# A change to a kernel

A Trainium2 kernel in raw Bass. Each change is traced through the code before it is run; then its result is given, and at the end why.

## The inputs

From the reference program:

~~~python
kernel_name = 'mk_flamingo_gated_d1_seqx_r8_882a5d'
~~~

The reference program's inputs, by name, type and shape:

~~~text
x: float32 [32, 128, 128]
ctx_768: float32 [32, 77, 96]
mask_BxS_bf1: bool [32, 128]
mask_BxS2_bf1: bool [32, 77]
g_xattn: float32 [1]
g_ffn: float32 [1]
L0_xattn_Wq: float32 [128, 128]
L0_xattn_Wk: float32 [96, 128]
L0_xattn_Wv: float32 [96, 128]
L0_xattn_W_film_in: float32 [128, 256]
L0_xattn_b_film_in: float32 [256]
L0_xattn_W_film_out: float32 [128, 256]
L0_xattn_b_film_out: float32 [256]
L0_xattn_g_norm_in: float32 [128]
L0_xattn_b_norm_in: float32 [128]
L0_xattn_g_norm_out: float32 [128]
L0_xattn_b_norm_out: float32 [128]
L0_xattn_g_ffn: float32 [128]
L0_xattn_b_ffn: float32 [128]
L0_xattn_W1: float32 [128, 512]
L0_xattn_b1: float32 [512]
L0_xattn_W2: float32 [512, 128]
L0_xattn_b2: float32 [128]
L0_xattn_log_dt: float32 [128]
L0_xattn_A_re: float32 [128, 64]
L0_xattn_A_im: float32 [128, 64]
L0_xattn_C_re: float32 [128, 64]
L0_xattn_C_im: float32 [128, 64]
L0_xattn_D_skip: float32 [128]
L0_xattn_mod_gate: float32 []
L0_ffn_router_w: float32 [8, 128]
L0_ffn_w1: float32 [8, 512, 128]
L0_ffn_b1: float32 [8, 512]
L0_ffn_w2: float32 [8, 128, 512]
L0_ffn_b2: float32 [8, 128]
~~~

## The kernel

This version passes the check below. Parts that the changes do not touch are left out, as marked.

~~~python
from contextlib import ExitStack
import concourse.bass as bass
from concourse import mybir
F32 = mybir.dt.float32
F16 = mybir.dt.float16
BF16 = mybir.dt.bfloat16
I32 = mybir.dt.int32
U32 = mybir.dt.uint32
U8 = mybir.dt.uint8
ALU = mybir.AluOpType
ACT = mybir.ActivationFunctionType
AX = mybir.AxisListType
B, T, D = 32, 128, 128
G, DV = 77, 96
H, DH = 4, 32
# ... lines 16 to 19 left out
GROUP = 4
# ... lines 21 to 23 left out
ROUNDS = 4
# ... lines 25 to 27 left out
PICKED = -3e38
# ... lines 29 to 40 left out
def wait(eng, sem, i, per, k):
    v = count(i, per, k)
    if isinstance(v, int) and v <= 0:
        return
    eng.wait_ge(sem, v)
def build(nc, t, out):
    with ExitStack() as ctx:
        def sb(name, shape, dt=F32):
            return ctx.enter_context(nc.sbuf_tensor(name, shape, dt))
# ... lines 50 to 52 left out
        XL = sb("XL", [128, B, D])
# ... lines 54 to 62 left out
        Wq = sb("Wq", [D, D])
        Wk = sb("Wk", [DV, D])
        Wv = sb("Wv", [DV, D])
        WF = sb("WF", [D, 4 * D])
        film_row = sb("film_row", [33, 2, 4 * D], F16)
        part_ones = sb("part_ones", [33, T], F16)
        ones_bf = sb("ones_bf", [128, T], BF16)
        row_params = sb("row_params", [128, 4 * D + 3])
        g_in, b_in, g_out, b_out = (row_params[:, k * D:(k + 1) * D] for k in range(4))
        mod = row_params[:, 4 * D:4 * D + 1]
        gates = row_params[:, 4 * D + 1:4 * D + 3]
        text_mask = sb("text_mask", [128, B], U8)
        text_w = sb("text_w", [128, B])
        ctx_mask = sb("ctx_mask", [128, B * G], U8)
        W1 = sb("W1", [D, HID])
        W2 = sb("W2", [128, CH, D])
        b1 = sb("b1", [128, CH])
        b2row = sb("b2row", [1, D])
        g_ffn = sb("g_ffn", [D, 1])
        b_ffn = sb("b_ffn", [D, 1])
        RW = sb("RW", [D, E])
        E1b = sb("E1b", [128, E, CH])
        late_rows = sb("late_rows", [128, E, D])
        film_bias = late_rows[0:33, 0:4, :].rearrange("p e d -> p (e d)")
        FI = late_rows[:, :, :].rearrange("p e d -> p (e d)").rearrange("p (j d) -> p j d", j=GROUP)
        E2b = late_rows[0:33, :, :]
        ident = sb("ident", [128, 128])
        anti = sb("anti", [128, 128])
        ones = sb("ones", [128, 128])
        mhalf = sb("mhalf", [128, GROUP])
        eps = sb("eps", [128, GROUP])
        idle = sb("idle", [1, 1])
        idle_pool = sb("idle_pool", [128, 1])
        taken = 0
        def scratch(width):
            nonlocal taken
            taken += width
            assert taken <= B * D
            return Y[:, :, :].rearrange("p b d -> p (b d)")[:, taken - width:taken]
        ctx_T = sb("ctx_T", [DV, GG])
        stats = sb("stats", [128, GROUP, 6])
        mv = sb("mv", [128, GROUP, 2])
        rs = sb("rs", [128, 8, GROUP])
        xl = sb("xl", [128, GROUP, D])
        xlT = sb("xlT", [128, GT])
        QT = sb("QT", [128, GT])
        KT = sb("KT", [128, GG])
        V = sb("V", [G, GROUP, D])
        V_next = sb("V_next", [G, GROUP, D])
        bias_rows = sb("bias_rows", [128, GG], BF16)
        S = scratch(H * GROUP * G).rearrange("p (h j g) -> p h j g", h=H, j=GROUP)
        left = [scratch(GROUP * G).rearrange("p (j g) -> p j g", j=GROUP),
                sb("left_odd", [128, GROUP, G])]
        top = sb("top", [128, ROUNDS, GROUP, 8])
        neg_max = sb("neg_max", [128, H, GROUP])
        P = scratch(H * GROUP * G).rearrange("p (h j g) -> p h j g", h=H, j=GROUP)
        A = scratch(H * GROUP * G).rearrange("p (h j g) -> p h j g", h=H, j=GROUP)
        total = sb("total", [128, H, GROUP])
        share = sb("share", [128, H, GROUP])
        AT = sb("AT", [G, GT])
        CT = sb("CT", [128, GT])
        tmp = sb("tmp", [128, GROUP, D])
        kg = {}
        at = 0
        for name in ("are", "aim", "cre", "cim", "ldt", "dt", "re", "tu", "th", "s2", "c2", "t0", "t1", "t2",
                     "em", "q", "nr", "ni", "xr", "xi", "P", "Q"):
            kg[name] = TOEP[:, at:at + D]
            at += D
        for name, w in (("mag", NL), ("sa", NL), ("ta", NL), ("tb", LO), ("sb", LO), ("U", LO), ("u2", LO)):
            kg[name] = TOEP[:, at:at + D * w].rearrange("p (d l) -> p d l", l=w)
            at += D * w
        assert at <= D * T
        steps_i = sb("steps_i", [128, NL], I32)
        steps = sb("steps", [128, NL])
        quarter = sb("quarter", [128, 2])
        sign2 = sb("sign2", [128, 1])
        minus1 = sb("minus1", [128, D])
        kern = kg["ta"].rearrange("p d l -> p (d l)")[:, 0:32 * HI]
        kern16 = kg["tb"].rearrange("p d l -> p (d l)").bitcast(F16).rearrange("p (k n) -> p k n", k=4)[:, 0:2, :]
        dskip = sb("dskip", [128, 32])
        dskip_up = sb("dskip_up", [128, 32])
        zero = sb("zero", [128, 128])
        kpad = nc.dram_tensor("kpad", [2, D, 2 * T], F16, kind="Internal")
# ... lines 146 to 156 stand in the diff
            if not isinstance(i, int):
                nc.vector.memset(idle[:, :], 0.0)
        def apart_pool(i):
            if not isinstance(i, int):
                nc.gpsimd.tensor_tensor(idle_pool[:, :], mhalf[:, 0:1], mhalf[:, 0:1], ALU.add)
        PER = dict(stats=GROUP, rstd=8, norm=GROUP, pool=7, tr=1, trev=1, bias=1, qkv=3, qkvev=3, scores=H,
                   S=H, neg=H, exp=H * GROUP, sel=H, sum=H,
                   share=2, weights=1, attnT=1, attnTev=1, cT=1, cTev=1, film=GROUP, fo=GROUP, xin=2, fi=GROUP)
        def mean_var(eng, src, mvt, signal):
            for j in range(GROUP):
                nc.vector.bn_stats(stats[:, j, :], src(j)).then_inc(st.bn_done, 1)
            for j in range(GROUP):
                eng.wait_ge(st.bn_done, j + 1)
                nc.vector.bn_aggr(mvt[:, j, :], stats[:, j, :]).then_inc(signal, 1)
            eng.sem_clear(st.bn_done)
        def stats_a(eng, i):
            wait(eng, st.x_loaded, i, 16, 16)
            wait(eng, st.norm_a, i, GROUP, 0)
            wait(eng, st.rstd_a, i, 8, 0)
            apart(eng, i)
            mean_var(eng, lambda j: X[:, bass.ds(i * GROUP + j, 1), :], mv, st.stats_a)
        def rstd_a(eng, i):
            wait(eng, st.stats_a, i, PER["stats"], GROUP)
            wait(eng, st.norm_a, i, GROUP, 0)
            wait(eng, st.pool_a, i, PER["pool"], 0)
            mean, var = mv[:, :, 0], mv[:, :, 1]
            ve, r, nmr, vr, r2 = (rs[:, k, :] for k in range(5))
            k = 0
            def step(ins):
                nonlocal k
                k += 1
                ins.then_inc(st.rstd_a, 1)
            def last():
                wait(eng, st.rstd_a, i, 8, k)
            step(nc.gpsimd.tensor_tensor(ve, var, eps[:, :], ALU.add))
            last()
            step(nc.gpsimd.tensor_tensor(r, ve, mhalf[:, :], ALU.pow))
            last()
            step(nc.gpsimd.tensor_tensor(nmr, mean, r, ALU.mult))
            last()
            step(nc.gpsimd.tensor_tensor(nmr, nmr, minus1[:, 0:GROUP], ALU.mult))
            step(nc.gpsimd.tensor_tensor(vr, var, r, ALU.mult))
            last()
            step(nc.gpsimd.tensor_tensor(vr, vr, r, ALU.mult))
            last()
            step(nc.gpsimd.tensor_tensor(vr, vr, eps[:, :], ALU.add))
            last()
            step(nc.gpsimd.tensor_tensor(r2, vr, mhalf[:, :], ALU.pow))
        def norm_a(eng, i):
            wait(eng, st.rstd_a, i, 8, 4)
            wait(eng, st.pool_a, i, PER["pool"], 0)
            wait(eng, st.tr_a, i, 1, 0)
# ... lines 209 to 218 stand in the diff
            wait(eng, st.pool_a, i, PER["pool"], 1 + GROUP)
            nc.gpsimd.tensor_tensor(tmp[:, :, :], tmp[:, :, :], g_in[:, :].unsqueeze(1).to_broadcast([128, GROUP, D]),
                                    ALU.mult).then_inc(st.pool_a, 1)
            wait(eng, st.pool_a, i, PER["pool"], 2 + GROUP)
            nc.gpsimd.tensor_tensor(XIN[:, sl(i), :], tmp[:, :, :],
                                    b_in[:, :].unsqueeze(1).to_broadcast([128, GROUP, D]),
                                    ALU.add).then_inc(st.pool_a, 1)
        def bias_a(eng, i):
            wait(eng, st.scores, i, H, 0)
            nc.vector.tensor_scalar(bias_rows[0:97, :], ctx_mask[0:97, bass.ds(i * GG, GG)], -MASKED, MASKED,
                                    ALU.mult, ALU.add).then_inc(st.bias_ready, 1)
        def tr_a(eng, i):
            wait(eng, st.norm_a, i, GROUP, GROUP)
            wait(eng, st.fo, i - 2, GROUP, 0)
            wait(eng, st.qkvev, i, 3, 0)
            for j in range(GROUP):
                last = nc.tensor.transpose(PS[:, 0, j * T:(j + 1) * T], xl[:, j, :], ident[:, :])
            last.then_inc(st.tr_a, 1)
        def trev_a(eng, i):
            wait(eng, st.tr_a, i, 1, 1)
            wait(eng, st.qkv, i, 3, 0)
            nc.scalar.activation(xlT[:, :], PS[:, 0, :], ACT.Copy).then_inc(st.trev_a, 1)
        def qkv_a(eng, i):
            wait(eng, st.trev_a, i, 1, 1)
            wait(eng, st.ctx_loaded, i, 16, 16)
            nc.tensor.matmul(PS[:, 1, :], Wq[:, :], xlT[:, :], start=True, stop=True).then_inc(st.qkv, 1)
            nc.tensor.matmul(PS[:, 2, 0:GG], Wk[:, :], ctx_T[:, :], start=True, stop=True).then_inc(st.qkv, 1)
            for j in range(GROUP):
                last = nc.tensor.matmul(PS[0:G, 0, j * D:(j + 1) * D], ctx_T[:, j * G:(j + 1) * G], Wv[:, :],
                                        start=True, stop=True)
            last.then_inc(st.qkv, 1)
        def qkvev_a(eng, i):
            wait(eng, st.scores, i, H, 0)
            wait(eng, st.qkv, i, 3, 1)
            nc.scalar.activation(QT[:, :], PS[:, 1, :], ACT.Copy).then_inc(st.qkvev, 1)
            wait(eng, st.qkv, i, 3, 2)
            nc.scalar.activation(KT[:, :], PS[:, 2, 0:GG], ACT.Copy).then_inc(st.qkvev, 1)
        def vev_a(eng, i):
            wait(eng, st.qkv, i, 3, 3)
            wait(eng, st.v_moved, i, 1, 0)
            nc.scalar.activation(V_next[:, :, :].rearrange("g j d -> g (j d)"), PS[0:G, 0, :],
                                 ACT.Copy).then_inc(st.qkvev, 1)
        def v_a(eng, i):
            wait(eng, st.cT, i, 1, 0)
            wait(eng, st.qkvev, i, 3, 3)
            nc.gpsimd.tensor_tensor(V[:, :, :], V_next[:, :, :],
                                    ones[0:G, :].unsqueeze(1).to_broadcast([G, GROUP, D]), ALU.mult).then_inc(st.v_moved, 1)
        def scores_a(eng, i, h):
            if h == 0:
                wait(eng, st.qkvev, i, 3, 2)
                wait(eng, st.bias_ready, i, 1, 1)
            wait(eng, st.S_ready, i, H, h + 1 - H)
            r = slice(h * DH, (h + 1) * DH)
            o = slice(h * DH, h * DH + 1)
            nc.tensor.matmul(PS[:, 4 + h, 0:GG], ones_bf[o, :], bias_rows[o, :], start=True, stop=False)
            for j in range(GROUP):
                last = nc.tensor.matmul(PS[:, 4 + h, j * G:(j + 1) * G], QT[r, j * T:(j + 1) * T],
                                        KT[r, j * G:(j + 1) * G], start=False, stop=j == GROUP - 1)
            last.then_inc(st.scores, 1)
        def s_a(eng, i, h):
            wait(eng, st.scores, i, H, h + 1)
            wait(eng, st.sel_done, i, H, h + 1 - H)
            wait(eng, st.exp_done, i, PER["exp"], (h + 1) * GROUP - PER["exp"])
            nc.scalar.activation(S[:, h, :, :].rearrange("p j g -> p (j g)"), PS[:, 4 + h, 0:GG], ACT.Copy,
                                 scale=SCALE).then_inc(st.S_ready, 1)
# ... lines 284 to 322 stand in the diff
            for j in range(GROUP):
                nc.scalar.activation(P[:, h, j, :], S[:, h, j, :], ACT.Exp,
                                     bias=neg_max[:, h, j:j + 1]).then_inc(st.exp_done, 1)
        def share_a(eng, i):
            wait(eng, st.sum_done, i, H, H)
            wait(eng, st.weights, i, 1, 0)
            nc.vector.reciprocal(share[:, :, :], total[:, :, :]).then_inc(st.share_done, 1)
            wait(eng, st.share_done, i, 2, 1)
            nc.vector.tensor_tensor(share[:, :, :], share[:, :, :],
                                    text_w[:, sl(i)].unsqueeze(1).to_broadcast([128, H, GROUP]),
                                    ALU.mult).then_inc(st.share_done, 1)
        def weights_a(eng, i):
            wait(eng, st.share_done, i, 2, 2)
            wait(eng, st.attnT, i, 1, 0)
            nc.gpsimd.tensor_tensor(A[:, :, :, :].rearrange("p h j g -> p (h j) g"),
                                    P[:, :, :, :].rearrange("p h j g -> p (h j) g"),
                                    share[:, :, :].rearrange("p h j -> p (h j)").unsqueeze(2)
                                    .to_broadcast([128, H * GROUP, G]), ALU.mult).then_inc(st.weights, 1)
        def attnT_a(eng, i):
            wait(eng, st.weights, i, 1, 1)
            wait(eng, st.fo, i, GROUP, 0)
            for j in range(GROUP):
                for h in range(H):
                    last = nc.tensor.matmul(PS[0:G, 3, j * T:(j + 1) * T], A[:, h, j, :], ident[:, :],
                                            start=h == 0, stop=h == H - 1)
            last.then_inc(st.attnT, 1)
        def attnTev_a(eng, i):
            wait(eng, st.attnT, i, 1, 1)
            wait(eng, st.cT, i, 1, 0)
            nc.scalar.activation(AT[:, :], PS[0:G, 3, :], ACT.Copy).then_inc(st.attnTev, 1)
        def cT_a(eng, i):
            wait(eng, st.attnTev, i, 1, 1)
            wait(eng, st.v_moved, i, 1, 1)
            for j in range(GROUP):
                last = nc.tensor.matmul(PS[:, 3, j * T:(j + 1) * T], V[:, j, :], AT[:, j * T:(j + 1) * T],
                                        start=True, stop=True)
            last.then_inc(st.cT, 1)
        def cTev_a(eng, i):
            wait(eng, st.cT, i, 1, 1)
            wait(eng, st.film, i, GROUP, 0)
            nc.scalar.activation(CT[:, :], PS[:, 3, :], ACT.Copy).then_inc(st.cTev, 1)
        bank_of = (1, 2, 0, 3)
        def film_a(eng, i):
            wait(eng, st.cTev, i, 1, 1)
            last = min(i + 2, N - 1) if isinstance(i, int) else i + 2
            wait(eng, st.qkvev, last, 3, 3)
            for j in range(GROUP):
                nc.tensor.matmul(PS[:, bank_of[j], :], part_ones[:, :], film_row[:, 0, :], start=True, stop=False)
                nc.tensor.matmul(PS[:, bank_of[j], :], CT[:, j * T:(j + 1) * T], WF[:, :], start=False,
                                 stop=True).then_inc(st.film, 1)
        def fo_a(eng, i, js):
            wait(eng, st.xin, i, PER["xin"], 0)
            for j in js:
                wait(eng, st.film, i, GROUP, j + 1)
                nc.scalar.activation(FI[:, j, :], PS[:, bank_of[j], 0:2 * D], ACT.Copy).then_inc(st.fi, 1)
                nc.scalar.activation(FO[:, bass.ds(i * GROUP + j, 1), :], PS[:, bank_of[j], 2 * D:],
                                     ACT.Copy).then_inc(st.fo, 1)
        def xin_a(eng, i):
            wait(eng, st.pool_a, i, PER["pool"], 3 + GROUP)
            wait(eng, st.fi, i, GROUP, GROUP)
            apart_pool(i)
            z = XIN[:, sl(i), :]
            nc.gpsimd.tensor_tensor(z, z, FI[:, :, 0:D], ALU.mult).then_inc(st.xin, 1)
            wait(eng, st.xin, i, PER["xin"], 1)
            apart_pool(i)
# ... lines 388 to 408 stand in the diff
                norm_a(eng, i + 1)
            exp_a(eng, i, 0)
            s_a(eng, i, 3)
            if has_prev:
                attnTev_a(eng, i - 1)
            if has_next:
                trev_a(eng, i + 1)
            exp_a(eng, i, 1)
            if has_prev:
                cTev_a(eng, i - 1)
            if has_next:
                qkvev_a(eng, i + 1)
                vev_a(eng, i + 1)
                s_a(eng, i + 1, 0)
            exp_a(eng, i, 2)
            if has_next:
                s_a(eng, i + 1, 1)
            if has_prev:
                fo_a(eng, i - 1, (0, 1))
            exp_a(eng, i, 3)
            if has_prev:
                fo_a(eng, i - 1, (2, 3))
            if has_next:
                s_a(eng, i + 1, 2)
        def pe_a(eng, i, has_prev, has_next):
            if has_prev:
                attnT_a(eng, i - 1)
            if has_next:
                tr_a(eng, i + 1)
            if has_prev:
                cT_a(eng, i - 1)
            if has_next:
# ... lines 441 to 445 left out
            if has_next:
                scores_a(eng, i + 1, 2)
                scores_a(eng, i + 1, 3)
        def steps_of(eng, body, between=(), first=2, last=1):
            for i in range(first):
                body(eng, i, i > 0, True)
                if i < len(between):
                    between[i]()
            with eng.Fori(first, N - last) as i:
                body(eng, i, True, True)
            for i in range(N - last, N):
                body(eng, i, True, i < N - 1)
# ... lines 458 to 478 left out
        hs, hT, x2n, x3T = tmp, xlT, xl, QT
# ... lines 480 to 490 left out
        def norm_stats(eng, i, src, mvt, signal):
            apart(eng, i)
            mean_var(eng, src, mvt, signal)
        def norm_factors(eng, i, mvt, rst, have, signal, used):
            wait(eng, have, i, GROUP, GROUP)
            wait(eng, used, i, GROUP, 0)
            nc.gpsimd.tensor_tensor(rst[:, 0, :], mvt[:, :, 1], eps[:, :], ALU.add).then_inc(signal, 1)
            wait(eng, signal, i, 4, 1)
            nc.gpsimd.tensor_tensor(rst[:, 1, :], rst[:, 0, :], mhalf[:, :], ALU.pow).then_inc(signal, 1)
            wait(eng, signal, i, 4, 2)
            nc.gpsimd.tensor_tensor(rst[:, 2, :], mvt[:, :, 0], rst[:, 1, :], ALU.mult).then_inc(signal, 1)
            wait(eng, signal, i, 4, 3)
            nc.gpsimd.tensor_tensor(rst[:, 2, :], rst[:, 2, :], minus1[:, 0:GROUP], ALU.mult).then_inc(signal, 1)
        def normalise(eng, i, dst, src, rst, have, signal):
            wait(eng, have, i, 4, 4)
            for j in range(GROUP):
                nc.scalar.activation(dst(j), src(j), ACT.Identity, bias=rst[:, 2, j:j + 1],
                                     scale=rst[:, 1, j:j + 1]).then_inc(signal, 1)
        def row(arr, i, j):
            return arr[:, bass.ds(i * GROUP + j, 1), :]
        def xt_b(eng, i):
            y = Y[:, sl(i), :]
            if isinstance(i, int) and i == 0:
                eng.wait_ge(st.y_ready, 8)
            nc.vector.tensor_tensor(y, y, FO[:, sl(i), 0:D], ALU.mult).then_inc(st2.xt, 1)
            wait(eng, st2.xt, i, 3, 1)
            nc.vector.tensor_tensor(y, y, FO[:, sl(i), D:2 * D], ALU.add).then_inc(st2.xt, 1)
            wait(eng, st2.xt, i, 3, 2)
            nc.vector.tensor_tensor(y, y, XL[:, sl(i), :], ALU.add).then_inc(st2.xt, 1)
# ... lines 520 to 555 left out
        def xt2_b(eng, i):
            wait(eng, st2.down, i, 1, 1)
            wait(eng, st2.n1, i, GROUP, GROUP)
            y = Y[:, sl(i), :]
            nc.vector.tensor_tensor(y, y, PS[:, 5, :].rearrange("p (j d) -> p j d", j=GROUP),
                                    ALU.add).then_inc(st2.xt2, 1)
# ... lines 562 to 567 left out
        def xb_b(eng, i):
            nc.gpsimd.tensor_tensor(X[:, sl(i), :], X[:, sl(i), :],
                                    b_out[:, :].unsqueeze(1).to_broadcast([128, GROUP, D]), ALU.add).then_inc(st2.xb, 1)
        def x1_b(eng, i):
# ... lines 572 to 576 left out
            nc.vector.tensor_tensor(X[:, sl(i), :], X[:, sl(i), :], x2n[:, :, :], ALU.add).then_inc(st2.x1, 1)
# ... lines 578 to 608 left out
        def logit_b(eng, i):
            wait(eng, st2.route, i, 1, 1)
            nc.vector.tensor_copy(logits[:, sl(i), :], PS[:, 7, 0:GROUP * E].rearrange("p (j e) -> p j e", e=E)
# ... lines 612 to 614 left out
        def has_after(i):
            return not isinstance(i, int) or i + 2 < N
        def dve_b(eng, i, has_prev, has_next):
            if has_after(i):
# ... lines 619 to 626 left out
        def pool_b(eng, i, has_prev, has_next):
            if has_after(i):
# ... lines 629 to 633 left out
        def act_b(eng, i, has_prev, has_next):
            if has_next:
# ... lines 636 to 641 left out
            if has_next:
# ... lines 643 to 645 left out
        def pe_b(eng, i, has_prev, has_next):
            up_b(eng, i)
            if has_next:
# ... lines 649 to 661 left out
        hids = XL[:, :, :].rearrange("p b d -> p (b d)").bitcast(F16).rearrange("p (s k c t) -> p s k c t", s=2, k=2, c=CH)
# ... lines 663 to 676 left out
        def gating_dve(eng):
# ... lines 678 to 695 left out
            link(nc.vector.tensor_reduce(gw[:, 2, :], gx[:, 1, :, :], AX.X, ALU.add))
            link(nc.vector.scalar_tensor_tensor(out=gw[:, 3, :], in0=gw[:, 2, :], scalar=1e-9, in1=gw[:, 1, :],
                                                op0=ALU.mult, op1=ALU.add))
            link(nc.vector.tensor_scalar(gw[:, 3, :], gw[:, 3, :], 1.0, None, ALU.add))
# ... lines 700 to 703 left out
            for k in range(2):
                link(nc.vector.tensor_tensor(gx[:, k, :, :], ids, i8f[:, :, k:k + 1].to_broadcast([128, B, E]),
                                             ALU.is_equal))
                link(nc.vector.tensor_tensor(gx[:, k, :, :], gx[:, k, :, :],
                                             gw[:, 4 + k, :].unsqueeze(2).to_broadcast([128, B, E]), ALU.mult))
            link(nc.vector.tensor_tensor(gate[:, :, :], gx[:, 0, :, :], gx[:, 1, :, :], ALU.add))
# ... lines 710 to 753 left out
        def acc_dve(eng, i, e):
            wait(eng, st3.edown, i, E, e + 1)
            wait(eng, st3.eacc, i, GROUP * E, GROUP * e)
            for j in range(GROUP):
                x = X[:, bass.ds(i * GROUP + j, 1), :]
                nc.vector.scalar_tensor_tensor(out=x, in0=PS[:, 4 + e % 2, j * D:(j + 1) * D].unsqueeze(1),
                                               scalar=gate[:, bass.ds(i * GROUP + j, 1), e], in1=x,
                                               op0=ALU.mult, op1=ALU.add).then_inc(st3.eacc, 1)
        def following(i, e, has_next):
            if e + 1 < E:
                return i, e + 1
            return (i + 1, 0) if has_next else None
        def pe_c(eng, i, has_prev, has_next):
            for e in range(E):
                if not has_prev and e == 0:
                    continue
                after = following(i, e, has_next)
# ... lines 771 to 773 left out
        def dve_c(eng, i, has_prev, has_next):
            for e in range(E):
                after = following(i, e, has_next)
# ... lines 777 to 779 left out
        def act_c(eng, i, has_prev, has_next):
# ... lines 781 to 794 left out
        def split_dve(eng, k):
            src, dst = ((E1, E1s), (E2, E2s_flat))[k]
# ... lines 797 to 807 left out
            nc.vector.scalar_tensor_tensor(out=dst[:, 1, :, :], in0=src, scalar=W_UP, in1=dst[:, 0, :, :],
# ... lines 809 to 814 left out
        def _(sp):
            def load(i):
                wait(sp, st.x_loaded, i, 16, 0)
                sp.dma_start(X[:, sl(i), :], t["x"][:, sl(i), :]).then_inc(st.x_loaded, 16)
# ... lines 819 to 821 left out
            for src, dst in ((t["Wq"], Wq[:, :]), (t["Wk"], Wk[:, :]), (t["Wv"], Wv[:, :])):
                sp.dma_start(dst, src).then_inc(st.loads_first, 16)
            sp.wait_ge(st.masks_clear, 1)
            for h in range(H):
# ... lines 826 to 857 left out
            with sp.Fori(0, N) as i:
                wait(sp, st3.eacc, i, GROUP * E, GROUP * E)
                sp.dma_start(out[:, sl(i), :], X[:, sl(i), :]).then_inc(st3.stored, 16)
            sp.wait_ge(st3.stored, 16 * N)
        @block.gpsimd
        def _(pool):
            nc.gpsimd.memset(ident[:, :], 0.0).then_inc(st.consts, 1)
            nc.gpsimd.memset(ones[:, :], 1.0).then_inc(st.consts, 1)
            nc.gpsimd.memset(mhalf[:, :], -0.5).then_inc(st.consts, 1)
# ... lines 867 to 895 left out
            ts("em", "em", 2.0, ALU.mult)
            pool.wait_ge(st.kg_act, 4)
            tt("q", "s2", "s2", ALU.mult)
            ts("q", "q", 2.0, ALU.mult)
            ts("t0", "q", -1.0, ALU.mult, 1.0, ALU.add)
            tt("t0", "em", "t0", ALU.mult)
            tt("nr", "t0", "q", ALU.subtract)
            tt("t1", "s2", "c2", ALU.mult)
            ts("t0", "em", 1.0, ALU.add, 2.0, ALU.mult)
            tt("ni", "t0", "t1", ALU.mult)
            tt("t0", "cre", "nr", ALU.mult)
            tt("t1", "cim", "ni", ALU.mult)
            tt("xr", "t0", "t1", ALU.subtract)
            tt("t0", "cre", "ni", ALU.mult)
            tt("t1", "cim", "nr", ALU.mult)
            tt("xi", "t0", "t1", ALU.add)
            tt("t0", "xr", "are", ALU.mult)
            tt("t1", "xi", "aim", ALU.mult)
            tt("t0", "t0", "t1", ALU.add)
            tt("t0", "t0", "t2", ALU.mult)
            link(nc.gpsimd.tensor_scalar(kg["P"], kg["t0"], sign2[:, :], None, ALU.mult))
            tt("t0", "xi", "are", ALU.mult)
            tt("t1", "xr", "aim", ALU.mult)
            tt("t0", "t0", "t1", ALU.subtract)
            tt("t0", "t0", "t2", ALU.mult)
            ts("Q", "t0", -2.0, ALU.mult)
            assert n == KG_POOL, n
            pool.wait_ge(st.kg_mag, NL)
            pool.wait_ge(st.kg_act, 6)
# ... lines 925 to 930 stand in the diff
                pool.wait_ge(st.kern_out, 5)
                k0 = kern.rearrange("a (d b) -> a d b", b=HI)[:, :, 0]
                nc.gpsimd.tensor_tensor(k0, k0, dskip_up[:, :], ALU.add).then_inc(st.kern_skip, 1)
                pool.wait_ge(st.kern_skip, 1)
                nc.gpsimd.tensor_copy(kern16[:, 0, :], kern).then_inc(st.kern_split, 1)
# ... lines 936 to 942 stand in the diff
            pool.wait_ge(st2.prep_pool, 3)
            steps_of(pool, pool_b, first=3, last=2)
            norm_factors(pool, N - 1, mv3, rs3, st2.s3, st2.r3, st2.n3)
        @block.scalar
        def _(act):
            act.dma_start(TOEP[:, 0:4 * D], t["AC"]).then_inc(st.loads_kernel, 16)
            act.dma_start(kg["ldt"], t["ldt"].to_broadcast([128, D])).then_inc(st.loads_kernel, 16)
            act.dma_start(row_params[:, :], t["row_params"].to_broadcast([128, 4 * D + 3])).then_inc(st.loads_first, 16)
            act.wait_ge(st.masks_clear, 2)
            for q in range(4):
                act.dma_start(dskip[32 * q:32 * q + 1, :], t["dskip"][:, 32 * q:32 * q + 32]).then_inc(st.loads_skip, 16)
            act.wait_ge(st.loads_kernel, 16 * 2)
            nc.scalar.activation(kg["dt"], kg["ldt"], ACT.Exp).then_inc(st.kg_act, 1)
            act.dma_start(W1[:, :], t["W1"]).then_inc(st.loads_mlp, 16)
            act.dma_start(W2[:, :, :], t["W2"]).then_inc(st.loads_mlp, 16)
            act.dma_start(b1[:, :], t["b1"]).then_inc(st.loads_mlp, 16)
            act.dma_start(b2row[:, :], t["b2"]).then_inc(st.loads_mlp, 16)
            act.dma_start(g_ffn[:, :], t["g_ffn"]).then_inc(st.loads_mlp, 16)
            act.dma_start(b_ffn[:, :], t["b_ffn"]).then_inc(st.loads_mlp, 16)
            act.dma_start(RW[:, :], t["RW"]).then_inc(st.loads_mlp, 16)
            act.dma_start(E1b[:, :, :], t["E1b"]).then_inc(st.loads_mlp, 16)
            act.wait_ge(st.kg_chain, 1)
            nc.scalar.activation(kg["th"], kg["re"], ACT.Tanh, scale=0.5).then_inc(st.kg_act, 1)
            def sines(names):
                for name in names:
                    nc.scalar.activation(kg[name], kg[name], ACT.Sin, scale=TWO_PI).then_inc(st.kg_act, 1)
            act.wait_ge(st.kg_chain, 9)
            sines(("s2", "c2"))
            for k, l in enumerate([HI * a for a in range(LO)] + list(range(HI))):
                nc.scalar.activation(kg["mag"][:, :, k], kg["re"], ACT.Exp, scale=float(l)).then_inc(st.kg_mag, 1)
            act.wait_ge(st.kg_chain, 22)
            sines(("sa", "sb"))
            norm_a(act, 0)
            trev_a(act, 0)
            qkvev_a(act, 0)
            vev_a(act, 0)
            for h in range(3):
                s_a(act, 0, h)
            def kernel_out():
                act.wait_ge(st.kg_mm, 1)
                for q in range(4):
                    o = slice(32 * q, 32 * q + LO)
# ... lines 985 to 991 stand in the diff
            nc.scalar.activation(W1g[:, :], W1[:, :], ACT.Copy, scale=g_ffn[:, :]).then_inc(st2.prep_act, 1)
            nc.scalar.activation(gates[:, :], gates[:, :], ACT.Tanh).then_inc(st2.prep_act, 1)
            attnTev_a(act, N - 1)
            rev_high(act, 4)
            cTev_a(act, N - 1)
            rev_high(act, 5)
            rev_high(act, 6)
            fo_a(act, N - 1, range(GROUP))
            rev_high(act, 7)
            for q in range(0, 8, 2):
                act.wait_ge(st.conv, q + 1)
                nc.scalar.activation(Y[:, :, 16 * q:16 * q + 16], PS[:, q, :].rearrange("p (d b) -> p b d", b=B),
                                     ACT.Copy, scale=1.0 / K_UP).then_inc(st.y_ready, 1)
            n1_b(act, 0)
            tr1ev_b(act, 0)
            steps_of(act, act_b, (lambda: split_act(act, 0), lambda: split_act(act, 1)), first=3, last=2)
            n3_b(act, N - 2)
            n2_b(act, N - 1)
            act.wait_ge(st3.split_low, 2)
            act.wait_ge(st2.xt, 3 * N)
            act.wait_ge(st3.bias_prep, 1)
            hidden_act(act, 0, 0)
            tr3ev_b(act, N - 2)
            n3_b(act, N - 1)
            tr3ev_b(act, N - 1)
            hidden_act(act, 0, 1)
            gating_act(act)
            steps_c(act, act_c)
        @block.vector
        def _(dve):
# ... lines 1022 to 1029 left out
            stats_a(dve, 0)
# ... lines 1031 to 1047 left out
            ts("t1", "t0", ROUND, ALU.add, -ROUND, ALU.add)
            tt("s2", "t0", "t1", ALU.subtract)
            ts("t0", "t0", 0.25, ALU.add)
            ts("t1", "t0", ROUND, ALU.add, -ROUND, ALU.add)
# ... lines 1052 to 1054 left out
            tt("xr", "xr", "xi", ALU.add)
            link(nc.vector.reciprocal(kg["t2"], kg["xr"]))
            dve.wait_ge(st.kg_act, 2)
            ts("em", "th", -1.0, ALU.mult, 1.0, ALU.add)
# ... lines 1059 to 1062 left out
            link(nc.vector.tensor_scalar(kg["tb"], kg["sa"][:, :, 0:LO], quarter[:, 1:2], None, ALU.add))
            link(nc.vector.tensor_scalar(kg["sa"], kg["sa"], quarter[:, 0:1], None, ALU.add))
            link(nc.vector.tensor_scalar(kg["ta"], kg["sa"], ROUND, -ROUND, ALU.add, ALU.add))
            link(nc.vector.tensor_tensor(kg["sa"], kg["sa"], kg["ta"], ALU.subtract))
            link(nc.vector.tensor_scalar(kg["sb"], kg["tb"], ROUND, -ROUND, ALU.add, ALU.add))
            link(nc.vector.tensor_tensor(kg["sb"], kg["tb"], kg["sb"], ALU.subtract))
            assert n == 22
            dve.wait_ge(st.loads_first, 16 * 12)
            nc.vector.tensor_scalar(text_w[:, :], text_mask[:, :], 1.0 / H, None, ALU.mult).then_inc(st.masks, 1)
            bias_a(dve, 0)
            nc.vector.tensor_scalar(WF[:, :], WF[:, :], mod[:, :], None, ALU.mult).then_inc(st.film_params, 1)
            nc.vector.memset(film_row[:, 0, :], 0.0).then_inc(st.film_params, 1)
            nc.vector.memset(part_ones[:, :], 1.0).then_inc(st.film_params, 1)
            for r in (0, 32):
                b = film_bias[r:r + 1, :]
                nc.vector.tensor_scalar(b, b, mod[r:r + 1, :], None, ALU.mult).then_inc(st.film_params, 1)
            dve.wait_ge(st.film_params, 5)
            for r in (0, 32):
                for k in range(2):
                    b = film_bias[r:r + 1, 2 * k * D:(2 * k + 1) * D]
                    nc.vector.tensor_scalar(b, b, 1.0, None, ALU.add).then_inc(st.film_params, 1)
            dve.wait_ge(st.film_params, 9)
            for r in (0, 32):
                nc.vector.tensor_copy(film_row[r:r + 1, r // 32, :], film_bias[r:r + 1, :]).then_inc(st.film_params, 1)
            dve.wait_ge(st.film_params, 11)
            nc.vector.tensor_tensor(film_row[32:33, 0, :], film_bias[32:33, :], film_row[32:33, 1, :],
                                    ALU.subtract).then_inc(st.film_params, 1)
            dve.wait_ge(st.kg_mag, NL)
            dve.wait_ge(st.kg_act, 6)
            link(nc.vector.tensor_tensor(kg["sa"], kg["sa"], kg["mag"], ALU.mult))
            dve.wait_ge(st.kg_pool, KG_POOL)
            link(nc.vector.tensor_tensor(kg["U"], kg["sa"][:, :, 0:LO], kg["P"].unsqueeze(2).to_broadcast([128, D, LO]),
                                         ALU.mult))
# ... lines 1096 to 1102 stand in the diff
                rev_low(dve, g)
            dve.wait_ge(st2.prep_act, 2)
            nc.vector.tensor_scalar(g_out[:, :], g_out[:, :], gates[:, 0:1], None, ALU.mult).then_inc(st2.prep_pool, 1)
            nc.vector.tensor_scalar(b_out[:, :], b_out[:, :], gates[:, 0:1], None, ALU.mult).then_inc(st2.prep_pool, 1)
            rev_low(dve, 7)
            for q in range(1, 8, 2):
                dve.wait_ge(st.conv, q + 1)
                nc.vector.tensor_scalar(Y[:, :, 16 * q:16 * q + 16], PS[:, q, :].rearrange("p (d b) -> p b d", b=B),
                                        1.0 / K_UP, None, ALU.mult).then_inc(st.y_ready, 1)
            xt_b(dve, 0)
            xt_b(dve, 1)
            steps_of(dve, dve_b, (lambda: split_dve(dve, 0), lambda: split_dve(dve, 1)), first=3, last=2)
            x1_b(dve, N - 1)
            low_dve(dve, 0, 0)
            for i in (N - 2, N - 1):
                keep_b(dve, i)
                logit_b(dve, i)
            dve.wait_ge(st2.logit, N)
            low_dve(dve, 0, 1)
            gating_dve(dve)
            steps_c(dve, dve_c)
        @block.tensor
        def _(pe):
            pe.wait_ge(st.consts, 11)
            tr_a(pe, 0)
            pe.wait_ge(st.loads_first, 16 * 12)
            pe.wait_ge(st.masks, 1)
            qkv_a(pe, 0)
            for h in range(H):
                scores_a(pe, 0, h)
            pe.wait_ge(st.kg_chain, KG_CHAIN)
            for d in range(D):
                q, r = d // 32, d % 32
                last = nc.tensor.matmul(PS[32 * q:32 * q + LO, 3, r * HI:(r + 1) * HI], kg["U"][:, d, :],
# ... lines 1137 to 1143 stand in the diff
                rev_pe(pe, g)
            pe.wait_ge(st.fo, (N - 1) * GROUP)
            pe.wait_ge(st.loads_mlp, 16 * 8)
            for c in range(CH):
                last = nc.tensor.matmul(PS[:, 0, c:c + 1], W1[:, c * 128:(c + 1) * 128], b_ffn[:, :], start=True, stop=True)
            last.then_inc(st2.prep_pe, 1)
            attnT_a(pe, N - 1)
            for g in range(4, 7):
                rev_pe(pe, g)
            cT_a(pe, N - 1)
            pe.wait_ge(st2.prep_pool, 1)
            film_a(pe, N - 1)
            pe.wait_ge(st.xin, N * PER["xin"])
            rev_pe(pe, 7)
            pe.wait_ge(st.toep_loaded, 16 * 8)
            pe.wait_ge(st.fo, N * GROUP)
            pe.wait_ge(st.rev_dve, N)
            for d in range(D):
                q, r = d // 16, d % 16
                o = PS[:, q, r * B:(r + 1) * B].rearrange("p (g j) -> p g j", g=N)
                nc.tensor.matmul(o, toep[:, 0, d, :], XR[:, :, 0, :, d], start=True, stop=False)
                nc.tensor.matmul(o, toep[:, 0, d, :], XR[:, :, 1, :, d], start=False, stop=False)
                last = nc.tensor.matmul(o, toep[:, 1, d, :], XR[:, :, 0, :, d], start=False, stop=True)
                if r == 15:
                    last.then_inc(st.conv, 1)
            pe.wait_ge(st.y_ready, 8)
            tr1_b(pe, 0)
            pe.wait_ge(st2.prep_pool, 3)
            pe.wait_ge(st2.prep_act, 1)
            steps_of(pe, pe_b, first=3, last=2)
# ... lines 1174 to 1228 left out
~~~

## The check

Each version is built for the chip and then run in the instruction-level simulator with its race detector on. The run must end, and the outputs must be finite and agree with the reference within bounds. A version can fail by a data race, a semaphore race, a deadlock, NaN or inf, wrong values, a read of memory that it has not written, or a refusal by the build. The simulator fills memory that was never written with NaN and refuses most reads of bytes that still belong to an earlier tile.

## Change 1, to the kernel above

~~~diff
--- before.py
+++ after.py
@@ -146,11 +146,10 @@
         S_ = {}
         for name in """loads_first loads_kernel loads_skip kg_mag loads_mlp loads_moe x_loaded ctx_loaded bn_done consts kg_chain kg_pool kg_act
             kg_mm kern_out kern_skip kern_split kpad_written toep_loaded masks masks_clear v_moved rev rev_act rev_dve film_params stats_a rstd_a norm_a pool_a tr_a trev_a bias_ready qkv
-            qkvev scores S_ready max_done repl_done_even repl_done_odd neg_done exp_done sel_done sum_done share_done weights attnT
+            qkvev scores S_ready max_done repl_done left_done neg_done exp_done sel_done sum_done share_done weights attnT
             attnTev cT cTev film fo fi xin conv y_ready""".split():
             S_[name] = sem(name)
         st = type("Sems", (), S_)
-        repl_done_of = (st.repl_done_even, st.repl_done_odd)
         def sl(i):
             return bass.ds(i * GROUP, GROUP)
         def apart(eng, i):
@@ -209,10 +208,11 @@
             for j in range(GROUP):
                 nc.scalar.activation(xl[:, j, :], X[:, bass.ds(i * GROUP + j, 1), :], ACT.Identity,
                                      bias=rs[:, 2, j:j + 1], scale=rs[:, 1, j:j + 1]).then_inc(st.norm_a, 1)
+        def keep_a(eng, i):
+            wait(eng, st.norm_a, i, GROUP, GROUP)
+            nc.gpsimd.tensor_copy(XL[:, sl(i), :], xl[:, :, :]).then_inc(st.pool_a, 1)
         def affine_a(eng, i):
-            wait(eng, st.norm_a, i, GROUP, GROUP)
             wait(eng, st.rstd_a, i, 8, 8)
-            nc.gpsimd.tensor_copy(XL[:, sl(i), :], xl[:, :, :]).then_inc(st.pool_a, 1)
             for j in range(GROUP):
                 nc.gpsimd.tensor_scalar(tmp[:, j, :], xl[:, j, :], rs[:, 4, j:j + 1], None,
                                         ALU.mult).then_inc(st.pool_a, 1)
@@ -284,39 +284,39 @@
         def topk_a(eng, i, h):
             wait(eng, st.S_ready, i, H, h + 1)
             apart(eng, i)
-            l, repl_done = left[h % 2], repl_done_of[h % 2]
+            l = left[h % 2]
             for r in range(ROUNDS):
                 for j in range(GROUP):
                     if r:
-                        eng.wait_ge(repl_done, (r - 1) * GROUP + j + 1)
+                        eng.wait_ge(st.repl_done, (r - 1) * GROUP + j + 1)
                     src = l[:, j, :] if r else S[:, h, j, :]
                     nc.vector.max(top[:, r, j, :], src).then_inc(st.max_done, 1)
+                if r == 0:
+                    wait(eng, st.exp_done, i, PER["exp"], (h + 1) * GROUP - PER["exp"])
+                    eng.wait_ge(st.max_done, GROUP)
+                    nc.vector.tensor_scalar(neg_max[:, h, :], top[:, 0, :, 0], -1.0, None,
+                                            ALU.mult).then_inc(st.neg_done, 1)
+                    wait(eng, st.sel_done, i, H, h - 1)
+                    apart(eng, i)
                 for j in range(GROUP):
                     eng.wait_ge(st.max_done, r * GROUP + j + 1)
                     src = l[:, j, :] if r else S[:, h, j, :]
-                    nc.vector.match_replace(l[:, j, :], top[:, r, j, :], src, PICKED).then_inc(repl_done, 1)
-                if r == 0:
-                    wait(eng, st.exp_done, i, PER["exp"], (h + 1) * GROUP - PER["exp"])
-                    nc.vector.tensor_scalar(neg_max[:, h, :], top[:, 0, :, 0], -1.0, None,
-                                            ALU.mult).then_inc(st.neg_done, 1)
-                    if h:
-                        select_a(eng, i, h - 1)
-                if r == 1 and h:
+                    signal = st.left_done if r == ROUNDS - 1 else st.repl_done
+                    nc.vector.match_replace(l[:, j, :], top[:, r, j, :], src, PICKED).then_inc(signal, 1)
+                if r == 2 and h:
                     sum_a(eng, i, h - 1)
             eng.sem_clear(st.max_done)
+            eng.sem_clear(st.repl_done)
         def select_a(eng, i, h):
             wait(eng, st.exp_done, i, PER["exp"], (h + 1) * GROUP)
-            eng.wait_ge(repl_done_of[h % 2], ROUNDS * GROUP)
+            wait(eng, st.left_done, i, PER["exp"], (h + 1) * GROUP)
+            apart_pool(i)
             p = P[:, h, :, :]
-            nc.vector.scalar_tensor_tensor(out=p, in0=left[h % 2][:, :, :], scalar=PICKED, in1=p, op0=ALU.is_equal,
+            nc.gpsimd.scalar_tensor_tensor(out=p, in0=left[h % 2][:, :, :], scalar=PICKED, in1=p, op0=ALU.is_equal,
                                            op1=ALU.mult).then_inc(st.sel_done, 1)
-            eng.sem_clear(repl_done_of[h % 2])
         def sum_a(eng, i, h):
             wait(eng, st.sel_done, i, H, h + 1)
             nc.vector.tensor_reduce(total[:, h, :], P[:, h, :, :], AX.X, ALU.add).then_inc(st.sum_done, 1)
-        def finish_a(eng, i, h):
-            select_a(eng, i, h)
-            sum_a(eng, i, h)
         def exp_a(eng, i, h):
             wait(eng, st.neg_done, i, H, h + 1)
             wait(eng, st.weights, i, 1, 0)
@@ -388,21 +388,26 @@
             nc.gpsimd.tensor_tensor(z, z, FI[:, :, D:], ALU.add).then_inc(st.xin, 1)
         def dve_a(eng, i, has_prev, has_next):
             if has_next:
-                stats_a(eng, i + 1)
                 bias_a(eng, i + 1)
-            topk_a(eng, i, 0)
-            topk_a(eng, i, 1)
-            topk_a(eng, i, 2)
-            topk_a(eng, i, 3)
-            finish_a(eng, i, 3)
+            for h in range(H):
+                topk_a(eng, i, h)
+            if has_after(i):
+                stats_a(eng, i + 2)
+            sum_a(eng, i, H - 1)
             share_a(eng, i)
         def pool_a(eng, i, has_prev, has_next):
             if has_next:
                 rstd_a(eng, i + 1)
+                keep_a(eng, i + 1)
+            select_a(eng, i, 0)
+            if has_next:
                 affine_a(eng, i + 1)
+            select_a(eng, i, 1)
             v_a(eng, i)
             if has_prev:
                 xin_a(eng, i - 1)
+            select_a(eng, i, 2)
+            select_a(eng, i, 3)
             weights_a(eng, i)
         def act_a(eng, i, has_prev, has_next):
             if has_next:
@@ -925,6 +930,7 @@
             link(nc.gpsimd.tensor_tensor(kg["sb"], kg["sb"], kg["mag"][:, :, 0:LO], ALU.mult))
             link(nc.gpsimd.tensor_tensor(kg["u2"], kg["sb"], kg["Q"].unsqueeze(2).to_broadcast([128, D, LO]), ALU.mult))
             pool.wait_ge(st.loads_first, 16 * 12)
+            keep_a(pool, 0)
             affine_a(pool, 0)
             def kernel_parts():
                 pool.wait_ge(st.loads_skip, 16 * 4)
@@ -936,7 +942,7 @@
                 pool.wait_ge(st.kern_split, 1)
                 nc.gpsimd.tensor_tensor(kern16[:, 1, :], kern, kern16[:, 0, :],
                                         ALU.subtract).then_inc(st.kern_split, 1)
-            steps_of(pool, pool_a, (kernel_parts,))
+            steps_of(pool, pool_a, (kernel_parts,), last=2)
             xin_a(pool, N - 1)
             for i in range(2):
                 norm_factors(pool, i, mv1, rs1, st2.s1, st2.r1, st2.n1)
@@ -985,7 +991,7 @@
                     nc.scalar.activation(kern[o, :], PS[o, 3, :], ACT.Copy, scale=K_UP).then_inc(st.kern_out, 1)
                 act.wait_ge(st.loads_skip, 16 * 4)
                 nc.scalar.activation(dskip_up[:, :], dskip[:, :], ACT.Copy, scale=K_UP).then_inc(st.kern_out, 1)
-            steps_of(act, act_a, (kernel_out,))
+            steps_of(act, act_a, (kernel_out,), last=2)
             for g in range(4):
                 rev_high(act, g)
             act.wait_ge(st.loads_mlp, 16 * 8)
@@ -1096,7 +1102,8 @@
             dve.wait_ge(st.kg_pool, KG_POOL + 2)
             link(nc.vector.tensor_tensor(kg["U"], kg["U"], kg["u2"], ALU.add))
             assert n == KG_CHAIN, n
-            steps_of(dve, dve_a)
+            stats_a(dve, 1)
+            steps_of(dve, dve_a, last=2)
             dve.wait_ge(st2.prep_pe, 1)
             nc.vector.tensor_tensor(b1p[:, :], b1[:, :], PS[:, 0, 0:CH], ALU.add).then_inc(st2.prep_pool, 1)
             for g in range(7):
@@ -1137,7 +1144,7 @@
                                         kg["sa"][:, d, LO:NL], start=True, stop=True, skip_group_check=True)
             last.then_inc(st.kg_mm, 1)
             pe.wait_ge(st.film_params, 12)
-            steps_of(pe, pe_a, (lambda: pe.wait_ge(st.kern_out, 4),))
+            steps_of(pe, pe_a, (lambda: pe.wait_ge(st.kern_out, 4),), last=2)
             pe.wait_ge(st.S_ready, N * H)
             pe.wait_ge(st.xin, (N - 1) * PER["xin"])
             for g in range(4):
~~~

### Trace

Step 1. The hunks in order.
- Semaphores: `repl_done_even`, `repl_done_odd` leave; `repl_done`, `left_done` enter, so the number stays level.
- `keep_a` is split out of `affine_a` (xl to XL, `pool_a`).
- `topk_a`: neg_max moves ahead of the first match_replace; `sel_done` wait; last round signals `left_done`; `sum_a` moves to r == 2; `repl_done` is cleared at the end.
- `select_a` moves from Vector to GpSimd. `finish_a` leaves.
- `dve_a`: stats for i + 2 after the top-k; `pool_a`: four selects interleaved.
- Pool prologue: `keep_a(pool, 0)`. DVE prologue: `stats_a(dve, 1)`. All four `steps_of` calls take last=2.

Step 2. Names and trip counts. N = 32/4 = 8. `has_after` is defined later in the same function, but `dve_a` is called only inside the blocks, after that definition. Trips are 0, 1, Fori 2..5, then 6, 7. `has_after` is true for a symbolic i, so stats reach 5 + 2 = 7; ints 0 and 1 give 2 and 3; 6 and 7 give none. With `stats_a(0)` and `stats_a(1)` up front, every group is done once and in order, four increments each. Had last stayed 1, trip 6 would have asked for group 8; last=2 closes that.

Step 3. Is mv overwritten early? `stats_a(i+2)` waits `norm_a` at 4(i+2), which is norm(i+1), and `rstd_a` at 8(i+2), all eight steps of i+1. Both belong to the start of trip i on ACT and Pool. They need stats(i+1), made at the end of trip i-1, or by `stats_a(dve, 1)` for i = 0. That one waits norm_a >= 4 and rstd_a >= 8, which group 0 supplies. mv is safe.

Step 4. `keep_a`/`affine_a`. pool_a counts per group: keep 1, scale 4, two tensor_tensor, still 7. The `1 + GROUP` and `2 + GROUP` waits fit. `affine_a` lost its norm_a wait, but `keep_a` of the same group precedes it on Pool and waits for it. Can norm_a overwrite xl between them? norm_a(i+1) waits pool_a 7(i+1), so norm of the following group needs both. tmp: the last reader of group i is covered by `rstd_a(i+1)` waiting 7(i+1).

Step 5. `topk_a` counts. Rounds 0..2 give repl_done 12; the largest wait is (3-1)*4+4 = 12, at max of r = 3, j = 3. The clear comes after that on the same queue, with no increment outstanding. max_done reaches 16 and is waited at 16 before its clear. neg reads top[:,0,:,0] after `wait_ge(st.max_done, GROUP)`, so its read is covered. A symbolic wait followed by a constant one, with no filler between, also stood in the old `select_a`.

Step 6. left buffers. left_done rises 4 per head, 16 per group; select(i,h) waits 16i + 4(h+1), and this is a cumulative count never cleared. Values for i = 2: 36, 40, 44, 48. Before writing left[h%2], DVE waits sel_done 4i + h - 1. At h = 0, i = 2 that is 7: select(1,2), the last reader of left[0]. At h = 1 it is 8: select(1,3). At h = 2 it is 9: select(2,0). Each closes its own reuse. On trips 0 the nonpositive or zero counts skip.

Step 7. S and P. `s_a(i+1,0)` waits sel_done 4i+1, and a select implies left_done, thus all max and match_replace reads of S. exp_done covers the exp reads. P[h]: exp(h) before select by exp_done; select before sum by sel_done; sum before share, weights; the next exp waits weights. Pool's own select then weights read is bridged by share_done.

Step 8. top[:,3,j] is read by the last match_replace of head h, and DVE no longer waits for it before max of head h+1 writes it in round 3. Does this race? The instructions share a queue, and a full three rounds of later DVE instructions with completion waits lie between. Strict FIFO is stated for VectorE in the Trainium skill's TensorE page, while its VectorE page warns only of a same-engine read after write. This is a write after read. Small risk.

Step 9. Deadlock, trip i. Pool: rstd, keep (ACT's first action norm(i+1) needs only rstd 4), select0 (exp0, top-k 0), affine, select1, v_a, xin(i-1), select2, select3. ACT reaches vev(i+1), which needs v_a(i), hence select1, hence exp1: exp1 is earlier on ACT. v_a needs cT(i-1), whose attnTev is before exp1. xin(i-1) needs fi of all four, so `fo_a(i-1,(2,3))`, which is after exp3.

Step 10. Does exp3 need select2, which waits behind xin? exp3 needs neg_done(3). DVE issues that in round 0 of top-k 3, before it waits sel_done 4i+2 and before sum(2) at r = 2. Top-k 2 needs only sum(1), so select1, which lies before xin. Between, ACT's `s_a(i+1,1)` needs sel_done 4i+2: select1 again. `s_a(i+1,2)` needs select2 but comes after fo. film(i-1) needs qkvev(i+1), already past. The chain is acyclic. PE lines 441 to 445 are left out; they are untouched, and their order is unseen.

Step 11. Trip 0 and tail. `kernel_parts` waits kern_out 5, supplied by ACT after its trip 0; ACT's `s_a(1,2)` needs sel_done 3, given inside Pool's trip 0. In trip 7, select3, sum, share, weights run, and attnT(7) on PE follows weights, so Y's scratch is released before conv overwrites it. film in trip 6 takes min(7,7) = 7.

Step 12. Legality of `nc.gpsimd.scalar_tensor_tensor`: left and P are SBUF, both fp32, 128 partitions from partition 0, 3-D patterns. No PSUM operand, no accumulator. GpSimd already runs tensor_scalar, tensor_tensor with pow. The Trainium skill does not say whether GpSimd takes this instruction with is_equal. The compare of copied PICKED values has no rounding question: -3e38 is the same fp32 both times. Left open as the main doubt.

Step 13. Weighing. No count, buffer or cycle fails on the printed lines. The riskiest new access is Pool's read of left[h%2] beside DVE's rewrite; `wait(eng, st.sel_done, i, H, h - 1)` and the left_done wait close it. What remains is a possible build refusal of the GpSimd instruction and the unwaited top[:,3] reuse. The forecast is a pass.

Verdict before the run: it passes the check (chance of passing: 72 in 100).

### Result

The version was refused by the build.

~~~text
ValueError: I-302: Engine Pool is invalid for TensorScalarPtr instruction. Must be DVE. A scalar_tensor_tensor runs only on the Vector engine (DVE), and the compiler refuses the program. Use nc.vector.scalar_tensor_tensor
  line 945, in _: steps_of(pool, pool_a, (kernel_parts,), last=2)
  line 456, in steps_of: body(eng, i, i > 0, True)
  line 402, in pool_a: select_a(eng, i, 0)
  line 315, in select_a: nc.gpsimd.scalar_tensor_tensor(out=p, in0=left[h % 2][:, :, :], scalar=PICKED, in1=p, op0=ALU.is_equal,
~~~

## Trying a fix

Step 12 left this open: I-302 refuses `nc.gpsimd.scalar_tensor_tensor` at line 315, reached through 402, 456 and 945, because Engine Pool cannot issue TensorScalarPtr. The select must remain on GpSimd but as two instructions it accepts, `tensor_scalar` and `tensor_tensor`, with a counted wait between them for the mask.

~~~diff
--- before.py
+++ after.py
@@ -147,5 +147,5 @@
         for name in """loads_first loads_kernel loads_skip kg_mag loads_mlp loads_moe x_loaded ctx_loaded bn_done consts kg_chain kg_pool kg_act
             kg_mm kern_out kern_skip kern_split kpad_written toep_loaded masks masks_clear v_moved rev rev_act rev_dve film_params stats_a rstd_a norm_a pool_a tr_a trev_a bias_ready qkv
-            qkvev scores S_ready max_done repl_done left_done neg_done exp_done sel_done sum_done share_done weights attnT
+            qkvev scores S_ready max_done repl_done left_done neg_done exp_done mask_done sel_done sum_done share_done weights attnT
             attnTev cT cTev film fo fi xin conv y_ready""".split():
             S_[name] = sem(name)
@@ -313,6 +313,8 @@
             apart_pool(i)
             p = P[:, h, :, :]
-            nc.gpsimd.scalar_tensor_tensor(out=p, in0=left[h % 2][:, :, :], scalar=PICKED, in1=p, op0=ALU.is_equal,
-                                           op1=ALU.mult).then_inc(st.sel_done, 1)
+            l = left[h % 2][:, :, :]
+            nc.gpsimd.tensor_scalar(l, l, PICKED, None, ALU.is_equal).then_inc(st.mask_done, 1)
+            wait(eng, st.mask_done, i, H, h + 1)
+            nc.gpsimd.tensor_tensor(p, l, p, ALU.mult).then_inc(st.sel_done, 1)
         def sum_a(eng, i, h):
             wait(eng, st.sel_done, i, H, h + 1)
~~~

Both instruction kinds already run on GpSimd here. The mask overwrites `left[h % 2]` only after `left_done`, and Vector rewrites that buffer only after `sel_done`, which follows the product. `mask_done` rises once per select, so its target is 4i + h + 1. New risks are one more semaphore and `is_equal` on GpSimd. The wait in `sum_a` at r == 2 also orders the reuse of `top[:, 3]`. A pass is likely. Chance of passing: 77 in 100.

The patched version failed with a data race.

~~~text
RaceCondition: Single-core race (core 0)
WRITE(idle_pool) without proper synchronization with prior op WRITE(idle_pool) which is Pool instruction #141, but this WRITE is only synchronized with Pool instructions through #140.
Prior Instruction I-524 :  PL TensorTensor wait:S[xin]>=R[Pool_tmp_521] out=[dt.float32@idle_pool_set:[[1, 128], [1, 1]]] in=[dt.float32@mhalf_set:[[4, 128], [1, 1]], dt.float32@mhalf_set:[[4, 128], [1, 1]]] op=AluOpType.add 
Current Instruction I-530 :  PL TensorTensor wait:S[left_done]>=R[Pool_tmp_526] out=[dt.float32@idle_pool_set:[[1, 128], [1, 1]]] in=[dt.float32@mhalf_set:[[4, 128], [1, 1]], dt.float32@mhalf_set:[[4, 128], [1, 1]]] op=AluOpType.add 
~~~

### A second try, on top of the first

The first cause was right and its fault is gone; the data race was hidden behind the refused build. In `pool_a`, `xin_a(eng, i - 1)` runs its second `apart_pool(i)` after `wait(eng, st.xin, ...)`: I-524, Pool instruction #141. Then `select_a(eng, i, 2)` waits on `left_done` and writes `idle_pool` again in I-530. The exp and top-k of head 2 depend on nothing after #140, so neither wait of the select covers #141. The line of the change at fault is `apart_pool(i)` in `select_a`. A repair can order the two writes or drop the later one. Dropping it suffices: `v_a` and `weights_a` also put two waits before a fixed-address Pool instruction with no filler, whereas waiting on `xin` would add a dependence that the select does not need.

~~~diff
--- before.py
+++ after.py
@@ -311,5 +311,4 @@
             wait(eng, st.exp_done, i, PER["exp"], (h + 1) * GROUP)
             wait(eng, st.left_done, i, PER["exp"], (h + 1) * GROUP)
-            apart_pool(i)
             p = P[:, h, :, :]
             l = left[h % 2][:, :, :]
~~~

The remaining writes of `idle_pool` are those in `xin_a`. The first is covered by the wait for `xin` at 1, and the second by `fo_a` of the next group, which waits for `xin` before giving `fi`. Vector's added filler follows a `max_done` wait that covers the earlier one. No count changes. The risk is another hazard in the loop or the tail that this stop hid, so a pass is likely but not sure. Chance of passing: 77 in 100.

The patched version passed the check.

The run confirms the split select and the removal of its filler together in the simulator; the patched version was not run on a chip. The refusal and the race are both cured, with the select still on GpSimd. It gives up the fused instruction and the filler that the change put in `select_a`. "The remaining writes of `idle_pool` are those in `xin_a`" holds only for the printed lines. No other printed place needs mending.

## Why change 1 failed

The first rule comes from the build message: a `scalar_tensor_tensor` runs only on the Vector engine. Before the change `select_a` issued it there.

The second rule comes from the detector: two GpSimd instructions that write the same bytes need an order that it can follow, even on one queue and even when nobody reads the value. The kernel's `apart_pool` raises no semaphore, so a wait can cover its write only through a later Pool instruction that does. Before the change, of the printed lines only `xin_a` called it. Its first filler is followed by the multiply and the wait for `xin` at 1. Its second is followed by the add, whose count `fo_a` of the next group awaits before it gives `fi`. The new call in `select_a` came after that second filler with no wait for the add.

On a chip. The build refuses this version, so no program exists and nothing reaches a chip.

The trace in hindsight. Step 12 reached the faulty line and asked the right question, but left it open, and step 13 forecast a pass. Step 12 checked memory, partitions and dtype, then leaned on Pool running `tensor_scalar` and `tensor_tensor`, which are other instructions. Every other printed `scalar_tensor_tensor`, in `gating_dve`, `acc_dve` and `split_dve`, is an `nc.vector` call, as was the old `select_a`. That is a warning, not a proof, and the engine rule itself was needed.

Step 1 lists the move of `select_a` but not the `apart_pool(i)` added to it, and no step follows `idle_pool`. Step 13's "No count, buffer or cycle fails on the printed lines" is therefore false: the race on that buffer can be read from `xin_a` standing before `select_a(eng, i, 2)` in `pool_a`.

Step 8 is also false where it says that DVE no longer waits for the last match_replace of head h before `top[:,3]` is rewritten. In head h + 1, `if r == 2 and h:` runs `sum_a` for head h, which waits `sel_done` at 4i + h + 1. That select had waited `left_done` at 16i + 4(h + 1). For the next trip's head 0, `sum_a(eng, i, H - 1)` does the same. The suspected reuse is ordered, and step 13 is wrong to list it as unwaited. The patched version keeps both waits.

To carry over. When a change moves an instruction from `nc.vector` to `nc.gpsimd`, check that Pool accepts that exact instruction. Legal operands, and Pool's use of `tensor_scalar` and `tensor_tensor`, do not show that it takes a fused `scalar_tensor_tensor`. Trace added filler instructions too: on Vector or GpSimd, one that writes the same bytes as the previous filler needs a wait or an explicit drain that covers it.
